# A change to a kernel

A Trainium2 kernel in raw Bass. Each change is traced through the code before it is run; then its result is given, and at the end why.

## The kernel

This version passes the check below. Parts that the changes do not touch are left out, as marked.

~~~python
from contextlib import ExitStack
import numpy as np
import concourse.bass as bass
from concourse import mybir
F32 = mybir.dt.float32
F32R = mybir.dt.float32r
BF16 = mybir.dt.bfloat16
F16 = mybir.dt.float16
FP8 = mybir.dt.float8e4
I32 = mybir.dt.int32
U32 = mybir.dt.uint32
ALU = mybir.AluOpType
ACT = mybir.ActivationFunctionType
AX = mybir.AxisListType
P = 128
NT = 8
D = 256
EPS = 1e-5
MAGIC = 12582912.0
HALF = 1536.0
MAGIC_HALF = MAGIC + 0x6600
FAR = -float(2.0 ** 100)
E7 = 64
CAP = 192
FIRST, LAST = 4, 62
LOWS = 5
ROW = 288
# ... lines 28 to 33 stand in the diff
WN = (("w1", 1408, 704 * 256), ("w3", 1408, 704 * 256), ("w2", 1536, 704 * 256), ("g2", 2048, 1 << 18),
      ("v2", 2048, 1 << 18), ("o2", 2048, 1 << 18))
def expert(n):
    shift = FIRST + E7 - LAST
    return n if n < FIRST else n + shift - FIRST if n < LAST else n - LAST + FIRST
class Count:
    def __init__(self, sem, base):
        self.sem, self.base = sem, base
    def at(self, n):
        return self.sem, self.base + n
class Signals:
    def __init__(self, nc, ctx):
        self.nc, self.ctx = nc, ctx
        self.sems, self.value = {}, {}
# ... lines 48 to 56 left out
class Room:
    def __init__(self, nc, at):
        self.nc, self.at = nc, at
# ... lines 60 to 72 left out
def memory(nc, ctx, m):
    m.B = [ctx.enter_context(nc.psum_tensor(f"bank{i}", [P, 512], F32)) for i in range(8)]
# ... lines 75 to 78 left out
    m.X = a("X", [P, NT, D])
    hn = a.at
    m.HN = a("HN", [P, NT, D])
    m.ident, m.ones, m.before = [a(n, [P, P]) for n in ("ident", "ones", "before")]
# ... lines 83 to 85 left out
    m.mv = a("mv", [P, NT, 2])
    m.ve, m.rs, m.sh, m.idf, m.segf = [a(n, [P, NT]) for n in ("ve", "rs", "sh", "idf", "segf")]
    m.zt = a("zt", [P, ROW])
    m.place = a("place", [P, NT])
# ... lines 90 to 96 stand in the diff
    m.rsum = a("rsum", [P, 12])
# ... lines 98 to 102 left out
    rest = a.at
    a = Room(nc, rest)
# ... lines 105 to 110 stand in the diff
    m.CN = a("CN", [P, NT, D])
    m.CT = a("CT", [P, 4, 2, D])
    after_context = a.at
    m.w0 = a("w0", [P, 3, 1536], F32R)
# ... lines 115 to 118 left out
    m.w0raw = a("w0raw", [P, 3, 1536])
    m.w0q = a("w0q", [P, 3, 1536], FP8)
    m.sl = [a(f"sl{i}", [P, 512]) for i in range(2)]
    m.u0 = [a(f"u0{i}", [P, 2, 512]) for i in range(2)]
    m.u0h, m.u0l = [[a(f"u0{n}{i}", [P, 2, 512], F32R) for i in range(2)] for n in "hl"]
# ... lines 124 to 128 left out
    m.hh, m.hl = [a("h" + n, [P, 4, 512], F32R) for n in "hl"]
# ... lines 130 to 177 left out
    a.at = al.at
# ... lines 179 to 182 left out
    m.iota = a("iota", [P, 256])
# ... lines 184 to 187 left out
    top = a.at
# ... lines 189 to 237 left out
    m.top7, m.fit7 = a("top7", [1, 1]), a("fit7", [1, 1], I32)
# ... lines 239 to 261 left out
    assert a.at <= top + 5120
    a = Room(nc, rest)
    m.rw7 = [a(f"rw7{i}", [P, NT, 2, D]) for i in range(2)]
    assert a.at <= rest + 7 * 5120
# ... lines 266 to 271 stand in the diff
    f.mx, f.mc, f.rc, f.dg, f.du = [al(f"{tag}x{i}", [P, NT]) for i in range(5)]
    f.hmx, f.hmc, f.hrc, f.dh = [al(f"{tag}y{i}", [P, NT]) for i in range(4)]
    f.xf = [ax(f"{tag}xf{i}", [P, D]) for i in range(3)]
# ... lines 275 to 282 left out
def mm3(T, out, lh, ll, rh, rl, first, last, **kw):
    T.matmul(out, lh, rh, start=first, stop=False, **kw)
    T.matmul(out, lh, rl, start=False, stop=False, **kw)
    return T.matmul(out, ll, rh, start=False, stop=last, **kw)
def low_half(a, n):
    return a.bitcast(BF16).rearrange("p (n two) -> p n two", two=2)[:, 0:n, 0]
class Norm:
    def __init__(self, nc, m, sig, turned=True, rows=None, width=1.0, shifted=0):
# ... lines 291 to 296 stand in the diff
    def vector_stats(self, t, x):
        V, m = self.nc.vector, self.m
        V.wait_ge(*x)
        V.bn_stats(m.st[:, t, :], m.X[:, t, :]).then_inc(self.bn.sem, 1)
        V.wait_ge(*self.bn.at(t + 1))
        V.bn_aggr(m.mv[:, t, :], m.st[:, t, :]).then_inc(self.mv.sem, 1)
    def vector_var(self, g):
        V, m = self.nc.vector, self.m
        p = slice(2 * g, 2 * g + 2)
        V.wait_ge(*self.mv.at(2 * g + 2))
        V.tensor_scalar(m.ve[:, p], m.mv[:, p, 1], EPS, self.width, ALU.add, ALU.mult).then_inc(self.var.sem, 1)
    def gpsimd_rstd(self, g):
        G, m = self.nc.gpsimd, self.m
        p = slice(2 * g, 2 * g + 2)
        G.wait_ge(*self.var.at(g + 1))
        G.tensor_tensor(m.rs[:, p], m.ve[:, p], m.neghalf[:], ALU.pow).then_inc(self.rstd.sem, 1)
    def vector_apply(self, g):
        V, m = self.nc.vector, self.m
        V.wait_ge(*self.rstd.at(g + 1))
# ... lines 316 to 321 stand in the diff
            G.wait_ge(*self.rstd.at(g + 1))
            G.tensor_scalar(m.sh[:, t:t + 1], m.mv[:, t, 0:1], m.rs[:, t:t + 1], -1.0, ALU.mult,
                            ALU.mult).then_inc(self.shift.sem, 1)
        for t in (2 * g, 2 * g + 1):
            G.wait_ge(*self.shift.at(t + 1))
            G.tensor_scalar(self.rows[:, t, :], m.X[:, t, :], m.rs[:, t:t + 1], m.sh[:, t:t + 1], ALU.mult,
# ... lines 328 to 334 stand in the diff
            for j in range(2):
                i = T.transpose(m.B[g % 2][:, c * 256 + j * 128:c * 256 + j * 128 + 128],
                                m.HN[:, 2 * g + j, c * 128:c * 128 + 128], m.ident[:])
        i.then_inc(self.tr.sem, 1)
    def scalar_high(self, g):
        A, m = self.nc.scalar, self.m
        A.wait_ge(*self.tr.at(g + 1))
        A.copy(m.HTh[:, :, 256 * g:256 * g + 256],
               m.B[g % 2][:].rearrange("p (c n) -> p c n", c=2)).then_inc(self.hth.sem, 1)
    def vector_low(self, g):
        V, m = self.nc.vector, self.m
        w = slice(256 * g, 256 * g + 256)
        V.wait_ge(*self.hth.at(g + 1))
        V.tensor_tensor(m.HTl[:, :, w], m.B[g % 2][:].rearrange("p (c n) -> p c n", c=2),
                        m.HTh[:, :, w].bitcast(F32), ALU.subtract).then_inc(self.htl.sem, 1)
    def vector_rest(self, x):
        self.vector_stats(7, x(7))
        self.vector_var(3)
        self.vector_low(2)
        self.vector_apply(3)
    def gpsimd(self):
# ... lines 356 to 364 stand in the diff
    def sync():
# ... lines 366 to 373 stand in the diff
            S.dma_start(m.w0raw[:, k, :], io["w0"][:, k, :]).then_inc(m.ld_w0[k].sem, 16)
# ... lines 375 to 377 left out
        S.wait_ge(*m.const.at(6))
        for e in range(expert(FIRST), E7, 8):
            n = min(8, E7 - e)
            S.dma_start(m.buf_in[e * CAP:(e + n) * CAP, :].rearrange("(p r) n -> p r n", r=2 * n),
                        m.zt[0:96, :].unsqueeze(1).to_broadcast([96, 2 * n, ROW])).then_inc(m.zeroed.sem, 16)
    def gpsimd():
        G, c = nc.gpsimd, m.const
        G.memset(m.ident[:], 0.0).then_inc(c.sem, 1)
        G.wait_ge(*c.at(1))
        G.affine_select(out=m.ident[:], in_=m.ident[:], compare_op=ALU.not_equal, fill=1.0, base=0,
                        pattern=[[-1, P]], channel_multiplier=1).then_inc(c.sem, 1)
        G.memset(m.neghalf[:], -0.5).then_inc(c.sem, 1)
        G.memset(m.ones[:], 1.0).then_inc(c.sem, 1)
        G.memset(m.zt[:, 0:BASE], 0.0).then_inc(c.sem, 1)
        G.memset(m.zt[:, BASE:ROW], float(NONE)).then_inc(c.sem, 1)
        G.iota(m.placei[:], pattern=[[2, NT]], base=0, channel_multiplier=2 * NT).then_inc(c.sem, 1)
        G.wait_ge(*c.at(7))
# ... lines 395 to 404 stand in the diff
    done = m.xfinal = lambda t: x.at(16 * (t // 4) + 12 + t % 4 + 1)
    nxt = m.next_norm = Norm(nc, m, sig)
    up, gate, hid, hidh, hidl, down = [sig(n, 16) for n in ("up", "gate", "hid", "hid_hi", "hid_lo", "down")]
    em = sig("token_masks", 8)
    m.cth, m.ctl = sig("ctxT_hi", 4), sig("ctxT_lo", 4)
    w0q, m.w0r = sig("w0_fp8", 3), sig("w0", 3)
    def bank(k, f):
        return 2 + (2 * k + f) % 4
    def tensor_up(k):
        n, e = divmod(k, 4)
        if e == 0:
            T.wait_ge(*norm.htl.at(2 * n + 2))
# ... lines 417 to 455 left out
                nxt.tensor_turn(1)
# ... lines 457 to 462 stand in the diff
                norm.scalar_high(1)
        for k in range(8):
            for f in range(2):
                A.wait_ge(*up.at(2 * k + f + 1))
                A.activation(m.sl[f][:], B[bank(k, f)][:], ACT.Silu).then_inc(gate.sem, 1)
                A.wait_ge(*hid.at(2 * k + f + 1))
                A.copy(m.u0h[k % 2][:, f, :], m.u0[k % 2][:, f, :]).then_inc(hidh.sem, 1)
# ... lines 470 to 472 left out
            if k in (1, 3, 5):
                A.wait_ge(*w0q.at(k // 2 + 1))
# ... lines 475 to 478 left out
    def vector_masks():
# ... lines 480 to 489 left out
    def vector_add(k, banks=(0, 1)):
# ... lines 491 to 502 left out
    def vector_stats(t):
        norm.vector_stats(t, m.ld_x[t // 2].at(16))
        if t % 2:
            norm.vector_var(t // 2)
# ... lines 507 to 557 left out
    def gpsimd():
        norm.gpsimd()
        for k in range(8):
            for f in range(2):
                G.wait_ge(*hidh.at(2 * k + f + 1))
                G.tensor_tensor(m.u0l[k % 2][:, f, :], m.u0[k % 2][:, f, :], m.u0h[k % 2][:, f, :].bitcast(F32),
                                ALU.subtract).then_inc(hidl.sem, 1)
# ... lines 565 to 571 stand in the diff
    norm = m.next_norm
    x = m.x = sig("x", 8)
    m.xfinal = lambda t: x.at(t + 1)
    done = m.xfinal
    m.norm = norm
    nxt = m.next_norm = Norm(nc, m, sig, False, width=32.0)
    up, gate, hid, hidh, hidl = [sig(n, 12) for n in ("up", "gate", "hid", "hid_hi", "hid_lo")]
    part, down, scaled = sig("down_part", 10), sig("down", 8), sig("down_scaled", 8)
# ... lines 580 to 586 stand in the diff
    down_bank = (0, 1, 6, 7)
    m.l0f_scaled = scaled
    def sync_load(k):
        name, cols, _ = WN[k]
# ... lines 591 to 597 stand in the diff
        S.dma_start(m.xraw[:], io["w4"]).then_inc(m.w4ld.sem, 16)
    def tensor_up(k):
        n, i6 = divmod(k, 6)
        bg, bu = 2 + 2 * (k % 2), 3 + 2 * (k % 2)
        if i6 == 0:
            T.wait_ge(*norm.htl.at(2 * n + 2))
        if k == 0:
            T.wait_ge(*m.w0r.at(3))
        if k >= 2:
            T.wait_ge(*hid.at(k - 1))
        c6 = slice(i6 * 128, i6 * 128 + 128)
        w = slice(n * 512, n * 512 + 512)
        for bank, wt in ((bg, gwv), (bu, uwv)):
# ... lines 611 to 633 left out
    def tensor():
        for k in range(15):
            if 1 <= k < 12:
                tensor_up(k)
            if k in (1, 2):
                norm.tensor_turn(k + 1)
            if k >= 3:
                tensor_down(k - 3)
    def scalar():
        A.wait_ge(*m.ld_scale.at(48))
        A.wait_ge(*m.ld_ctx.at(16))
        for k in range(12):
            A.wait_ge(*up.at(k + 1))
            A.activation(m.sg0[k % 2][:], B[2 + 2 * (k % 2)][:], ACT.Silu,
                         scale=m.gs[:, k % 6:k % 6 + 1]).then_inc(gate.sem, 1)
# ... lines 649 to 708 left out
    m.gpsimd_add, m.l0f_up = gpsimd_add, tensor_up
    return {"tensor": tensor, "scalar": scalar, "vector": vector, "gpsimd": gpsimd, "sync": sync}
def l1x(nc, io, m, sig):
    T, V, A, G, S, B = nc.tensor, nc.vector, nc.scalar, nc.gpsimd, nc.sync, m.B
    norm, prev = m.next_norm, m.xfinal
    x = m.x = sig("x", NT)
    done = m.xfinal = lambda t: x.at(t + 1)
    nxt = m.next_norm = Norm(nc, m, sig, False)
# ... lines 717 to 739 left out
        S.dma_start(m.iota[:], io["iota"].partition_broadcast(P)).then_inc(m.tabld.sem, 16)
# ... lines 741 to 786 left out
        t, heads = pair(k)
# ... lines 788 to 805 left out
        t, heads = pair(k)
# ... lines 807 to 877 left out
        t, heads = pair(k)
# ... lines 879 to 959 left out
    T, V, A, G, S, B = nc.tensor, nc.vector, nc.scalar, nc.gpsimd, nc.sync, m.B
    nh, nk = hid // 2, (hid + 127) // 128
    norm, prev = m.next_norm, m.xfinal
    x = m.x_of[hid] = sig("x", NT)
    done = m.xfinal = lambda t: x.at(t + 1)
    nxt = m.next_norm = Norm(nc, m, sig, shifted=6)
# ... lines 966 to 972 left out
    up, gate, hd = [sig(n, 2 * NT) for n in ("up", "gate", "hid_p" if bias else "hid")]
# ... lines 974 to 1017 left out
        pb, hl = B[6][:].bitcast(BF16), low_half(f.h[t % 3][:], hid)
# ... lines 1019 to 1048 left out
    def scalar_gate(t):
        if t % 2 == 0:
            A.wait_ge(*dg.at(t // 2 + 1))
        for c2 in range(2):
            A.wait_ge(*up.at(2 * t + c2 + 1))
            A.activation(f.sg[c2][:], B[2 + 2 * c2][:, 0:nh], ACT.Silu, scale=f.dg[:, t:t + 1]).then_inc(gate.sem, 1)
# ... lines 1055 to 1121 left out
    def vector_add(t):
        V.wait_ge(*dm.at(t + 1))
        V.wait_ge(*dh.at(t + 1))
        if bias:
            V.wait_ge(*xb.at(t + 1))
        V.scalar_tensor_tensor(m.X[:, t, :], B[7][:, 0:D], f.dh[:, t:t + 1], m.X[:, t, :], ALU.mult,
                               ALU.add).then_inc(x.sem, 1)
# ... lines 1129 to 1193 left out
    parts = {"tensor": tensor, "scalar": scalar, "vector": vector, "gpsimd": gpsimd}
# ... lines 1195 to 1198 left out
    T, V, A, G, S, B = nc.tensor, nc.vector, nc.scalar, nc.gpsimd, nc.sync, m.B
    norm, prev = m.next_norm, m.xfinal
    x = m.x = sig("x", NT)
    done = m.xfinal = lambda t: x.at(t + 1)
    nxt = m.next_norm = Norm(nc, m, sig, False)
# ... lines 1204 to 1406 left out
    A, G = nc.scalar, nc.gpsimd
    hi, m.axl_done = sig("w6_hi", 4), sig("w6_lo", 4)
    def scalar(k):
        if 3 <= k < 7:
            A.wait_ge(*m.w4ld.at(16))
            A.copy(m.axh[:, k - 3], m.xraw[:, k - 3]).then_inc(hi.sem, 1)
    def gpsimd(k):
        if 3 <= k < 7:
            G.wait_ge(*hi.at(k - 2))
            G.tensor_tensor(m.axl[:, k - 3], m.xraw[:, k - 3], m.axh[:, k - 3].bitcast(F32),
                            ALU.subtract).then_inc(m.axl_done.sem, 1)
        if k == 8:
            m.gpsimd_bias()
    return {"scalar": scalar, "gpsimd": gpsimd}
class Segments:
    def __init__(self, nc, m, sig):
        self.nc, self.m = nc, m
        self.seg = sig("segment", 4)
        self.turned, m.segments_checked = self.seg.at(2), self.seg.at(4)
    def vector(self):
        V, m, seg = self.nc.vector, self.m, self.seg
# ... lines 1428 to 1435 left out
    T, V, A, G, S, B = nc.tensor, nc.vector, nc.scalar, nc.gpsimd, nc.sync, m.B
# ... lines 1437 to 1440 left out
    rope, turned, added = sig("rope_keys", 2), sig("rope_turned", 2), sig("rope_added", 1)
    rows, m.rows_done = sig("value_rows", 1), sig("value_rows_sbuf", 1)
# ... lines 1443 to 1529 left out
    T, V, A, G, S, B = nc.tensor, nc.vector, nc.scalar, nc.gpsimd, nc.sync, m.B
# ... lines 1531 to 1534 left out
    rope, turned, added, roph = [sig(n, c) for n, c in (
        ("rope_keys", 4), ("rope_turned", 4), ("rope_added", 2), ("rope_hi", 4))]
    m.keys_done = sig("keys", 4)
    unit, rows, m.rows_done = sig("ident_fp32r", 1), sig("value_rows", 1), sig("value_rows_sbuf", 1)
# ... lines 1539 to 1657 left out
    T, V, A, G, B = nc.tensor, nc.vector, nc.scalar, nc.gpsimd, m.B
    norm, prev = m.next_norm, m.xfinal
    m.norm = norm
# ... lines 1661 to 1750 left out
    def gpsimd():
        norm.gpsimd_rstd(3)
        G.wait_ge(*norm.hn.at(8))
        gpsimd_rope_low()
    return {"tensor": tensor, "scalar": scalar, "vector": vector, "gpsimd": gpsimd}
def l3p_wide(nc, io, m, sig):
    T, V, A, G, B = nc.tensor, nc.vector, nc.scalar, nc.gpsimd, m.B
    norm, prev = m.next_norm, m.xfinal
    m.norm = norm
# ... lines 1760 to 1859 left out
    def gpsimd():
        norm.gpsimd_rstd(3)
        G.wait_ge(*norm.hn.at(8))
        gpsimd_rope_low()
    return {"tensor": tensor, "scalar": scalar, "vector": vector, "gpsimd": gpsimd}
def l3x(nc, io, m, sig):
    T, V, A, G, B = nc.tensor, nc.vector, nc.scalar, nc.gpsimd, m.B
    prev_norm = m.norm
    x = m.x = sig("x", NT)
    done = m.xfinal = lambda t: x.at(t + 1)
    m.next_norm = Norm(nc, m, sig, rows=m.row7[:, :, 0:D])
    r, w7 = m.router, m.weights = Router(nc, io, m, sig), Weights(nc, io, m, sig)
    done = m.xfinal
    bank = B[5]
# ... lines 1874 to 1887 left out
        S = nc.sync
# ... lines 1889 to 1927 left out
    def tensor_turn(k):
        T.wait_ge(*pn.at(k + 1))
        if k >= 1:
            T.wait_ge(*pt.at(k))
        for i in range(4):
            r = T.transpose(B[4][:, i * 128:i * 128 + 128], m.p6n[k % 5][:, i, :], m.ident[:])
        r.then_inc(tr.sem, 1)
# ... lines 1935 to 2089 left out
    T, V, A, G, B = nc.tensor, nc.vector, nc.scalar, nc.gpsimd, m.B
    prev_norm = m.norm
    x = m.x = sig("x", NT)
    done = m.xfinal = lambda t: x.at(t + 1)
    m.next_norm = Norm(nc, m, sig, rows=m.row7[:, :, 0:D])
    r, w7 = m.router, m.weights = Router(nc, io, m, sig), Weights(nc, io, m, sig)
    done = m.xfinal
    bank = B[0]
# ... lines 2098 to 2111 left out
        S = nc.sync
# ... lines 2113 to 2350 left out
class Weights:
    def __init__(self, nc, io, m, sig):
        self.nc, self.io, self.m = nc, io, m
        self.ld = [sig(f"load{s}", 16 * (E7 // 8)) for s in range(8)]
        self.hi = sig("w7_hi", E7)
        self.lo_v, self.lo_g = sig("w7_lo_v", E7 - FIRST), sig("w7_lo_g", FIRST)
# ... lines 2357 to 2367 left out
        S, m = self.nc.sync, self.m
# ... lines 2369 to 2371 left out
    def scalar_high(self, e):
        A, m = self.nc.scalar, self.m
        A.wait_ge(*self.ld[e % 8].at(16 * (e // 8 + 1)))
        A.copy(self.high(e)[:], self.whole(e)).then_inc(self.hi.sem, 1)
    def vector_low(self, e):
        V = self.nc.vector
        V.wait_ge(*self.hi.at(e + 1))
        V.tensor_tensor(self.low(e)[:], self.whole(e), self.high(e)[:].bitcast(F32),
                        ALU.subtract).then_inc(self.lo_v.sem, 1)
    def gpsimd_low(self, e):
        G = self.nc.gpsimd
        G.wait_ge(*self.hi.at(e + 1))
        G.tensor_tensor(self.low(e)[:], self.whole(e), self.high(e)[:].bitcast(F32),
                        ALU.subtract).then_inc(self.lo_g.sem, 1)
class Router:
    def __init__(self, nc, io, m, sig):
        self.nc, self.io, self.m = nc, io, m
        self.norm = m.next_norm
# ... lines 2390 to 2393 left out
        self.cnt, self.sl, self.s8, self.si = [sig(n, c) for n, c in (
            ("counts", 4), ("slots", 4), ("slots8", 8), ("slot_ids", 28))]
        self.total, self.top, m.fit = sig("counts", 1), sig("largest", 1), sig("fit", 1)
# ... lines 2397 to 2399 left out
        self.places = sig("places", 5)
    def sync(self):
        S, m = self.nc.sync, self.m
        S.dma_start(m.rg[:], self.io["rg"]).then_inc(self.rld.sem, 16)
        S.dma_start(m.base7[:], self.io["base"]).then_inc(self.bld.sem, 16)
    def gpsimd_small(self):
        G, m = self.nc.gpsimd, self.m
        G.tensor_copy(m.oneb[:], m.ones[:]).then_inc(self.small.sem, 1)
        G.tensor_copy(m.beforeb[:], m.before[:]).then_inc(self.small.sem, 1)
    def gpsimd_places(self):
        G, m, c = self.nc.gpsimd, self.m, self.places
        G.tensor_copy(m.row7[:, :, BASE:ROW], m.place[:].unsqueeze(2).to_broadcast([P, NT, ROW - BASE])).then_inc(
            c.sem, 1)
        G.iota(m.my7i[:], pattern=[[2 * CAP, (LAST - FIRST) // 2], [P, 3]], base=expert(FIRST) * CAP + 1,
               channel_multiplier=1).then_inc(c.sem, 1)
# ... lines 2415 to 2418 left out
    def vector_stats(self, g, x):
        for t in (2 * g, 2 * g + 1):
            self.norm.vector_stats(t, x(t))
        self.norm.vector_var(g)
    def tensor_turn(self, g, bank):
        T, m = self.nc.tensor, self.m
# ... lines 2425 to 2431 left out
        A, m = self.nc.scalar, self.m
# ... lines 2433 to 2435 left out
    def scalar_high(self, g):
        A, m = self.nc.scalar, self.m
        w = slice(256 * g, 256 * g + 256)
        A.wait_ge(*self.ht32.at(g + 1))
        A.copy(m.HTh[:, :, w], m.hT32[:, :, w]).then_inc(self.norm.hth.sem, 1)
    def vector_low(self, g):
        V, m = self.nc.vector, self.m
        w = slice(256 * g, 256 * g + 256)
        V.wait_ge(*self.norm.hth.at(g + 1))
        V.tensor_tensor(m.HTl[:, :, w], m.hT32[:, :, w], m.HTh[:, :, w].bitcast(F32), ALU.subtract).then_inc(
            self.norm.htl.sem, 1)
    def tensor_logits(self, g, bank):
        T, m = self.nc.tensor, self.m
# ... lines 2449 to 2458 left out
        V, m, p = self.nc.vector, self.m, slice(2 * g, 2 * g + 2)
# ... lines 2460 to 2472 left out
        T, m = self.nc.tensor, self.m
# ... lines 2474 to 2484 left out
    def tensor_total(self, bank):
        T, m = self.nc.tensor, self.m
        T.wait_ge(*self.sl.at(4))
        for t in range(NT):
# ... lines 2489 to 2495 stand in the diff
        V.wait_ge(*self.cnt.at(g + 1))
        V.tensor_tensor(m.sl7[:, p, :].rearrange("p m n -> p (m n)"), bank[:, 0:128],
                        m.mk7[:, 128 * g:128 * g + 128], ALU.mult).then_inc(self.sl.sem, 1)
        V.wait_ge(*self.sl.at(g + 1))
# ... lines 2500 to 2504 left out
        V, m, c = self.nc.vector, self.m, self.si
# ... lines 2506 to 2519 left out
        G, m = self.nc.gpsimd, self.m
# ... lines 2521 to 2530 left out
        G.indirect_dma_start(out=m.buf_in, out_offset=bass.IndirectOffsetOnAxis(ap=m.si7[:, t, j:j + 1], axis=0),
                             in_=m.row7[:, t, :], in_offset=None).then_inc(m.scattered.sem, 16)
# ... lines 2533 to 2536 left out
        A, m = self.nc.scalar, self.m
# ... lines 2538 to 2541 left out
        V, m = self.nc.vector, self.m
# ... lines 2543 to 2552 left out
        V, m = self.nc.vector, self.m
# ... lines 2554 to 2569 left out
        for t in (2 * g, 2 * g + 1):
            V.tensor_scalar(m.wt7[:, t, :], m.wt7[:, t, :], m.r7[:, t:t + 1], None, ALU.mult).then_inc(self.wt.sem, 1)
# ... lines 2572 to 2578 stand in the diff
    def __init__(self, nc, m, sig, runs, others=0):
        self.nc, self.m = nc, m
        self.up, self.gate, self.hid, self.hidh, self.hidl = [sig(n, runs + others) for n in (
            "up", "gate", "hid", "hid_hi", "hid_lo")]
        self.down = sig("down", 2 * runs + others)
# ... lines 2584 to 2599 left out
    def scalar(self, i, at):
        self.scalar_gate(i, at)
        self.scalar_high(i, at)
    def scalar_gate(self, i, at):
        A, m, n = self.nc.scalar, self.m, i % 2
        A.wait_ge(*self.up.at(at + 1))
        A.activation(m.sg7[n][:], m.B[self.up_banks(i)[0]][0:96, :], ACT.Silu).then_inc(self.gate.sem, 1)
    def scalar_high(self, i, at):
        A, m, n = self.nc.scalar, self.m, i % 2
        A.wait_ge(*self.hid.at(at + 1))
        A.copy(m.h7h[n][:], m.h7[n][:]).then_inc(self.hidh.sem, 1)
    def vector(self, i, at):
        self.vector_hidden(i, at)
        self.vector_low(i, at)
    def vector_hidden(self, i, at):
        V, m, n = self.nc.vector, self.m, i % 2
        V.wait_ge(*self.gate.at(at + 1))
        V.tensor_tensor(m.h7[n][:], m.B[self.up_banks(i)[1]][0:96, :], m.sg7[n][:], ALU.mult).then_inc(self.hid.sem, 1)
    def vector_low(self, i, at):
        V, m, n = self.nc.vector, self.m, i % 2
        V.wait_ge(*self.hidh.at(at + 1))
        V.tensor_tensor(m.h7l[n][:], m.h7[n][:], m.h7h[n][:].bitcast(F32), ALU.subtract).then_inc(self.hidl.sem, 1)
# ... lines 2622 to 2633 left out
    def vector_add(self, i, e, n, downs, x, before):
# ... lines 2635 to 2643 left out
def head(nc, io, m, sig):
# ... lines 2645 to 2653 left out
    def down(i):
# ... lines 2655 to 2727 left out
    def gpsimd():
        r.norm.gpsimd_rstd(3)
        for step in range(m.scatter_steps, 13):
            r.gpsimd_scatters(2, step)
        for i in range(16):
            r.gpsimd_scatter(3, i)
    return {"tensor": tensor, "scalar": scalar, "vector": vector, "gpsimd": gpsimd, "sync": sync}
def few(nc, io, m, sig):
# ... lines 2736 to 2741 left out
    up, gate, hid, hidh, hidl, down = dense.up, dense.gate, dense.hid, dense.hidh, dense.hidl, dense.down
# ... lines 2743 to 2757 left out
    def rows(buf, e):
# ... lines 2759 to 2864 left out
    def scalar_gate(s):
        n, w = part(s)
        A.wait_ge(*up.at(s + 1))
        A.activation(m.sg7[s % 3][:, 0:CAP], B[2 + s % 2][0:96, 0:CAP], ACT.Silu).then_inc(gate.sem, 1)
# ... lines 2869 to 2907 left out
    def vector_low(s):
        n, w = part(s)
        V.wait_ge(*hidh.at(s + 1))
        V.tensor_tensor(m.h7l[n][:, w], m.h7[n][:, w], m.h7h[n][:, w].bitcast(F32), ALU.subtract).then_inc(hidl.sem, 1)
# ... lines 2912 to 3039 left out
    def scalar():
        for k in range(runs):
            dense.scalar(k, k)
            if k % 2 and FIRST + 8 + k // 2 < E7:
                w7.scalar_high(FIRST + 8 + k // 2)
# ... lines 3045 to 3061 left out
def program(nc, io, ctx):
# ... lines 3063 to 3069 stand in the diff
    value = reached(dict(sig.value))
    with nc.If(fit == 1):
        for part in few(nc, io, m, sig).values():
            part()
    sig.value = {name: value.get(name, 0) for name in sig.sems}
    with nc.Else():
# ... lines 3076 to 3082 stand in the diff
    loads = FIRST + NW
# ... lines 3084 to 3088 left out
def again(nc, m, sig):
# ... lines 3090 to 3099 left out
    def leave(engine):
        def wait():
            engine.drain().then_inc(left.sem, 1)
            engine.wait_ge(*left.at(5))
# ... lines 3104 to 3112 stand in the diff
             prepare_stage(nc, io, m, sig), attend_stage(nc, io, m, sig), head(nc, io, m, sig)]
    for engine in ("sync", "gpsimd", "tensor", "scalar", "vector"):
        for part in parts:
            if engine in part:
# ... lines 3117 to 3128 left out
def layouts(i):
    a = {k: np.asarray(v) for k, v in i.items()}
    def rows(m, n=None):
# ... lines 3132 to 3166 left out
    up = a["L3_ffn_up_proj_w"].reshape(64, 2, P, 96).transpose(0, 2, 1, 3).reshape(64, P, 192)
    dn = np.concatenate([a["L3_ffn_down_proj_w"], np.zeros((64, 32, D), np.float32)], 1)
    z["w7"] = np.concatenate([gp, up, dn], 2)
    z["base"] = np.tile(np.arange(E7, dtype=np.float32) * CAP + 1, 2)[None]
# ... lines 3171 to 3186 left out
~~~

## The check

Each version is built for the chip and then run in the instruction-level simulator with its race detector on. The run must end, and the outputs must be finite and agree with the reference within bounds. A version can fail by a data race, a semaphore race, a deadlock, NaN or inf, wrong values, a read of memory that it has not written, or a refusal by the build. The simulator fills memory that was never written with NaN and refuses most reads of bytes that still belong to an earlier tile.

## Change 1, to the kernel above

~~~diff
--- before.py
+++ after.py
@@ -28,6 +28,7 @@
 S8, W8, BASE = D, D + 8, D + 16
 NONE = 8 * 1024
 NEAR, BAD = 128, 1024.0
+FEW = 128
 RSC = float(1.0 / np.sqrt(np.float32(32)))
 SC4 = 1.0 / 16.0
 SC6 = float(np.float32(1.0) / np.sqrt(np.float32(192)))
@@ -90,7 +91,7 @@
     m.placei = a("placei", [P, NT], I32)
     m.ids, m.seg = a("ids", [P, NT], I32), a("seg", [P, NT], I32)
     m.ge, m.em = a("ge", [P, 3, NT]), a("em", [P, 4, NT])
-    m.bad = m.ge[:, 0:2, :]
+    m.bad = a("bad", [P, 3, NT])
     m.HTh, m.HTl = [a("HT" + n, [P, 2, 1024], F32R) for n in "hl"]
     after_turned = a.at
     m.CTh, m.CTl = [a("CT" + n, [P, 4, 2, D], F32R) for n in "hl"]
@@ -105,6 +106,7 @@
     m.CNh, m.CNl = [a("CN" + n, [P, NT, D], F32R) for n in "hl"]
     m.ax_at = (a.at, a.at + 8192)
     m.axh, m.axl = [a("x2" + n, [P, 4, 2 * D], F32R) for n in "hl"]
+    compact_memory(nc, m, rest, a.at)
     second = a.at
     m.xraw = a("xraw", [P, 4, 2 * D])
     context = a.at
@@ -266,6 +268,19 @@
     a = Room(nc, rest + NW * 5120 + 12 * 2048)
     m.rw7.append(Room(nc, a.at + NX * 3 * ROW * 4)("rw72", [P, NT, 2, D]))
     m.rw7.append(a("rw73", [P, NT, 2, D]))
+def compact_memory(nc, m, at, end):
+    a = Room(nc, at)
+    m.pick, m.pickT = a("pick", [P, NT, FEW]), a("pickT", [FEW, NT, P])
+    m.seq, m.seqi = a("seq", [P, FEW]), a("seqi", [P, FEW], I32)
+    m.own, m.owni = a("own", [P, 1]), a("owni", [P, 1], I32)
+    m.rank24, m.rank, m.nth = a("rank24", [P, 3, NT]), a("rank", [P, NT]), a("nth", [P, NT])
+    m.tot24 = a("tot24", [3 * NT, 1])
+    m.under, m.emc = a("under", [P, 3]), a("emc", [P, 2])
+    m.xch, m.xcl = [a("xc" + n, [P, 2, FEW], F32R) for n in "hl"]
+    m.slc, m.uc = a("slc", [P, 3, 2, FEW]), a("uc", [P, 3, 2, FEW])
+    m.uch, m.ucl = [a("uc" + n, [P, 3, 2, FEW], F32R) for n in "hl"]
+    m.yc = [a(f"yc{i}", [FEW, D]) for i in range(3)]
+    assert a.at <= end
 def ffn_memory(a, ax, ag, al, tag, hid, bias):
     f = Mem()
     nh, nk = hid // 2, (hid + 127) // 128
@@ -291,6 +306,7 @@
         self.nc, self.m, self.width = nc, m, width
         self.rows = m.HN if rows is None else rows
         self.bn, self.mv, self.hn = sig("bn", NT), sig("meanvar", NT), sig("normed", NT)
+        self.late = None
         self.var, self.rstd, self.shift = sig("var", 4), sig("rstd", 4), sig("shift", shifted)
         if turned:
             self.tr, self.hth, self.htl = sig("normed_T", 4), sig("normed_T_hi", 4), sig("normed_T_lo", 4)
@@ -316,6 +332,20 @@
         for t in (2 * g, 2 * g + 1):
             V.tensor_scalar(self.rows[:, t, :], m.X[:, t, :], m.mv[:, t, 0:1], m.rs[:, t:t + 1],
                             ALU.subtract, ALU.mult).then_inc(self.hn.sem, 1)
+    def applied(self, g):
+        return self.late.at(2 * g - 2) if self.late and g >= 2 else self.hn.at(2 * g + 2)
+    def gpsimd_shift(self, g):
+        G, m = self.nc.gpsimd, self.m
+        for t in (2 * g, 2 * g + 1):
+            G.wait_ge(*self.rstd.at(g + 1))
+            G.tensor_scalar(m.sh[:, t:t + 1], m.mv[:, t, 0:1], m.rs[:, t:t + 1], -1.0, ALU.mult,
+                            ALU.mult).then_inc(self.shift.sem, 1)
+    def scalar_apply(self, g):
+        A, m = self.nc.scalar, self.m
+        A.wait_ge(*self.shift.at(2 * g - 2))
+        for t in (2 * g, 2 * g + 1):
+            A.activation(self.rows[:, t, :], m.X[:, t, :], ACT.Identity, scale=m.rs[:, t:t + 1],
+                         bias=m.sh[:, t:t + 1]).then_inc(self.late.sem, 1)
     def gpsimd_apply(self, g):
         G, m = self.nc.gpsimd, self.m
         for t in (2 * g, 2 * g + 1):
@@ -328,7 +358,7 @@
                             ALU.add).then_inc(self.hn.sem, 1)
     def tensor_turn(self, g):
         T, m = self.nc.tensor, self.m
-        T.wait_ge(*self.hn.at(2 * g + 2))
+        T.wait_ge(*self.applied(g))
         if g >= 2:
             T.wait_ge(*self.htl.at(g - 1))
         for c in range(2):
@@ -356,9 +386,10 @@
         for g in range(4):
             self.gpsimd_rstd(g)
 def begin(nc, io, m, sig):
-    m.const = sig("consts", 10)
+    m.const = sig("consts", 14)
     m.ld_x = [sig(f"load{g}", 16) for g in range(4)]
     m.ld_ctxT, m.ld_ids, m.ld_ctx, m.ld_seg = [sig(f"load{i}", 16) for i in range(4, 8)]
+    m.ld_ctxT3 = sig("ld_rows4", 16)
     m.ld_w0 = [sig(f"load{k}", 16) for k in range(8, 11)]
     m.ld_scale = sig("load11", 48)
     m.zeroed = sig("slots_zeroed", 16 * 8)
@@ -366,8 +397,11 @@
         S = nc.sync
         for g in range(4):
             S.dma_start(m.X[:, 2 * g:2 * g + 2, :], io["x"][:, 2 * g:2 * g + 2, :]).then_inc(m.ld_x[g].sem, 16)
-        S.dma_start(m.CT[:], io["ctxT"]).then_inc(m.ld_ctxT.sem, 16)
-        S.dma_start(m.ids[:], io["ids"]).then_inc(m.ld_ids.sem, 16)
+            if g == 0:
+                S.dma_start(m.ids[:], io["ids"]).then_inc(m.ld_ids.sem, 16)
+            if g == 1:
+                S.dma_start(m.CT[:, 3], io["ctxT"][:, 3]).then_inc(m.ld_ctxT3.sem, 16)
+        S.dma_start(m.CT[:, 0:3], io["ctxT"][:, 0:3]).then_inc(m.ld_ctxT.sem, 16)
         S.dma_start(m.CN[:], io["ctx"]).then_inc(m.ld_ctx.sem, 16)
         S.dma_start(m.seg[:], io["seg"]).then_inc(m.ld_seg.sem, 16)
         for k in range(3):
@@ -395,10 +429,341 @@
         G.tensor_copy(m.place[:], m.placei[:]).then_inc(c.sem, 1)
         G.affine_select(out=m.before[:], in_=m.ones[:], compare_op=ALU.is_ge, fill=0.0, base=-1,
                         pattern=[[1, P]], channel_multiplier=-1).then_inc(c.sem, 1)
+        G.iota(m.seqi[:], pattern=[[1, FEW]], base=0, channel_multiplier=0).then_inc(c.sem, 1)
+        G.iota(m.owni[:], pattern=[[1, 1]], base=0, channel_multiplier=1).then_inc(c.sem, 1)
+        G.wait_ge(*c.at(11))
+        G.tensor_copy(m.seq[:], m.seqi[:]).then_inc(c.sem, 1)
+        G.tensor_copy(m.own[:], m.owni[:]).then_inc(c.sem, 1)
         G.tensor_copy(m.identb[:], m.ident[:]).then_inc(c.sem, 1)
-        G.wait_ge(*c.at(10))
+        G.wait_ge(*c.at(14))
     return {"sync": sync, "gpsimd": gpsimd}
 def l0x(nc, io, m, sig):
+    T, V, A, G, B = nc.tensor, nc.vector, nc.scalar, nc.gpsimd, m.B
+    norm = m.norm = Norm(nc, m, sig, shifted=4)
+    norm.late = sig("normed_hi", 4)
+    x = m.x = sig("x", 16)
+    done = m.xfinal = lambda t: x.at(4 + 4 * (t // 4) + t + 1)
+    nxt = m.next_norm = Norm(nc, m, sig)
+    up, gate, hid, hidh, hidl, down = [sig(n, c) for n, c in (
+        ("up", 4), ("gate", 4), ("hid", 4), ("hid_hi", 4), ("hid_lo", 4), ("down", 4))]
+    ge, em, few = sig("segment", 4), sig("token_masks", 4), sig("places", 9)
+    totals, ranks, pick = sig("counts", 1), sig("slots", 1), sig("chosen", NT)
+    turned, turnedc = sig("value_rows", 2), sig("value_rows_sbuf", 2)
+    rows, rowh, rowl = sig("normed_T_f32", 1), sig("latents_hi", 1), sig("latents_lo", 1)
+    upc, gatec, hidc, hidch, hidcl, downc = [sig(n, 2) for n in (
+        "scores", "exps", "masked", "heads_hi", "heads_lo", "heads")]
+    own, spread = sig("heads_out", 3), sig("down_part", 4)
+    m.cth, m.ctl = sig("ctxT_hi", 4), sig("ctxT_lo", 4)
+    w0q, m.w0r = sig("w0_fp8", 3), sig("w0", 3)
+    order = (3, 0, 1, 2)
+    def em24():
+        return m.em[:, 0:3, :].rearrange("p e t -> p (e t)")
+    def tensor_ranks():
+        T.wait_ge(*em.at(4))
+        T.matmul(B[7][0:3 * NT, 0:1], em24(), m.ones[:, 0:1], start=True, stop=True).then_inc(totals.sem, 1)
+        T.wait_ge(*few.at(1))
+        T.matmul(B[7][:, 32:32 + 3 * NT], m.before[:], em24(), start=True, stop=False)
+        T.matmul(B[7][:, 32:32 + 3 * NT], m.tot24[:].to_broadcast([3 * NT, P]), m.before[0:3 * NT, 0:3 * NT],
+                 start=False, stop=True)
+        T.matmul(B[7][:, 64:64 + 3 * NT], m.tot24[:].to_broadcast([3 * NT, P]), m.before[0:3 * NT, 1:1 + 3 * NT],
+                 start=True, stop=True).then_inc(ranks.sem, 1)
+    def tensor_rows():
+        for c in range(2):
+            for t in range(NT):
+                if c == 0:
+                    T.wait_ge(*pick.at(t + 1))
+                i = T.matmul(B[6][:, c * FEW:c * FEW + FEW], m.HN[:, t, c * 128:c * 128 + 128], m.pick[:, t, :],
+                             start=(t == 0), stop=(t == NT - 1))
+        i.then_inc(rows.sem, 1)
+    def tensor_pick_turn(h):
+        if h:
+            T.wait_ge(*turnedc.at(1))
+        else:
+            T.wait_ge(*few.at(9))
+        for i in range(4):
+            r = T.transpose(B[7][:, i * 128:i * 128 + 128], m.pick[:, 4 * h + i, :], m.ident[:])
+        r.then_inc(turned.sem, 1)
+    def tensor_up(n):
+        T.wait_ge(*norm.htl.at(2 * n + 2))
+        T.wait_ge(*m.ctl.at(1))
+        for f in range(2):
+            for c in range(2):
+                i = mm3(T, B[2 + 2 * n + f][:], m.CTh[:, 3, c, f * 128:f * 128 + 128],
+                        m.CTl[:, 3, c, f * 128:f * 128 + 128], m.HTh[:, c, n * 512:n * 512 + 512],
+                        m.HTl[:, c, n * 512:n * 512 + 512], c == 0, c == 1)
+            i.then_inc(up.sem, 1)
+    def few_bank(e):
+        return B[2 + e // 2][:, e % 2 * 256:e % 2 * 256 + 256].rearrange("p (f n) -> p f n", f=2)
+    def tensor_up_few(part):
+        if part == 0:
+            T.wait_ge(*rowl.at(1))
+            T.wait_ge(*hid.at(2))
+        for e in ((0, 1), (2,))[part]:
+            T.wait_ge(*m.ctl.at(e + 2))
+            for f in range(2):
+                for c in range(2):
+                    i = mm3(T, few_bank(e)[:, f, :], m.CTh[:, e, c, f * 128:f * 128 + 128],
+                            m.CTl[:, e, c, f * 128:f * 128 + 128], m.xch[:, c, :], m.xcl[:, c, :], c == 0, c == 1)
+        i.then_inc(upc.sem, 1)
+    def few_out(e):
+        return B[7][:, e * 256:e * 256 + 256] if e < 2 else B[6][:, 0:256]
+    def tensor_down_few(part):
+        T.wait_ge(*hidcl.at(part + 1))
+        if part == 0:
+            T.wait_ge(*turnedc.at(2))
+        for e in ((0, 1), (2,))[part]:
+            for f in range(2):
+                i = mm3(T, few_out(e), m.uch[:, e, f, :], m.ucl[:, e, f, :], m.CTh[:, e, f, :], m.CTl[:, e, f, :],
+                        f == 0, f == 1)
+        i.then_inc(downc.sem, 1)
+    def tensor_down(n):
+        T.wait_ge(*hidl.at(2 * n + 2))
+        if n == 0:
+            T.wait_ge(*norm.htl.at(4))
+        for j in range(2):
+            b = 4 * n + j
+            for i2 in range(2):
+                q = (2 * j + i2) * 128
+                for f in range(2):
+                    i = mm3(T, B[b][:, i2 * 256:i2 * 256 + 256], m.u0h[n][:, f, q:q + 128], m.u0l[n][:, f, q:q + 128],
+                            m.CTh[:, 3, f, :], m.CTl[:, 3, f, :], f == 0, f == 1)
+            i.then_inc(down.sem, 1)
+    def spread_bank(t):
+        return B[(2, 3, 6, 7)[t // 2]][:, t % 2 * 256:t % 2 * 256 + 256]
+    def tensor_spread(n):
+        if n == 0:
+            T.wait_ge(*own.at(3))
+        for t in range(4 * n, 4 * n + 4):
+            i = T.matmul(spread_bank(t), m.pickT[:, t, :], m.yc[2][:], start=True, stop=True)
+            if t % 2:
+                i.then_inc(spread.sem, 1)
+    def tensor():
+        T.wait_ge(*m.const.at(14))
+        tensor_ranks()
+        norm.tensor_turn(0)
+        norm.tensor_turn(1)
+        norm.tensor_turn(2)
+        norm.tensor_turn(3)
+        tensor_rows()
+        tensor_up(0)
+        tensor_pick_turn(0)
+        tensor_up_few(0)
+        tensor_up_few(1)
+        tensor_pick_turn(1)
+        tensor_up(1)
+        tensor_down_few(0)
+        tensor_down_few(1)
+        tensor_down(0)
+        tensor_spread(0)
+        tensor_down(1)
+        tensor_spread(1)
+        nxt.tensor_turn(0)
+        nxt.tensor_turn(1)
+        m.l0f_up(0)
+        T.wait_ge(*x.at(12))
+    def scalar_context(k):
+        if k == 0:
+            A.wait_ge(*m.ld_ctxT3.at(16))
+        if k == 1:
+            A.wait_ge(*m.ld_ctxT.at(16))
+        A.copy(m.CTh[:, order[k]], m.CT[:, order[k]]).then_inc(m.cth.sem, 1)
+    def scalar_gate(n):
+        for f in range(2):
+            A.wait_ge(*up.at(2 * n + f + 1))
+            if n:
+                A.wait_ge(*hid.at(f + 1))
+            A.activation(m.sl[f][:], B[2 + 2 * n + f][:], ACT.Silu).then_inc(gate.sem, 1)
+    def scalar_high(n):
+        for f in range(2):
+            A.wait_ge(*hid.at(2 * n + f + 1))
+            A.copy(m.u0h[n][:, f, :], m.u0[n][:, f, :]).then_inc(hidh.sem, 1)
+    def part_of(part):
+        return (slice(0, 2), slice(2, 3))[part]
+    def few_banks(part):
+        return B[2 + part][:, 0:(512, 256)[part]].rearrange("p (e f n) -> p e f n", f=2, n=FEW)
+    def scalar_gate_few(part):
+        A.wait_ge(*upc.at(part + 1))
+        A.activation(m.slc[:, part_of(part)], few_banks(part), ACT.Silu).then_inc(gatec.sem, 1)
+    def scalar_high_few(part):
+        A.wait_ge(*hidc.at(part + 1))
+        A.copy(m.uch[:, part_of(part)], m.uc[:, part_of(part)]).then_inc(hidch.sem, 1)
+    def scalar_pick(h):
+        A.wait_ge(*turned.at(h + 1))
+        A.copy(m.pickT[:, 4 * h:4 * h + 4, :], B[7][:].rearrange("p (t n) -> p t n", t=4)).then_inc(turnedc.sem, 1)
+    def scalar_w0(k):
+        A.wait_ge(*w0q.at(k + 1))
+        A.copy(m.w0[:, k, :], m.w0q[:, k, :]).then_inc(m.w0r.sem, 1)
+    def scalar():
+        scalar_context(0)
+        norm.scalar_high(0)
+        norm.scalar_high(1)
+        norm.scalar_apply(2)
+        norm.scalar_apply(3)
+        norm.scalar_high(2)
+        norm.scalar_high(3)
+        for k in range(1, 4):
+            scalar_context(k)
+        A.wait_ge(*rows.at(1))
+        A.copy(m.xch[:], B[6][:, 0:2 * FEW].rearrange("p (c n) -> p c n", c=2)).then_inc(rowh.sem, 1)
+        scalar_gate(0)
+        scalar_pick(0)
+        scalar_high(0)
+        scalar_gate_few(0)
+        scalar_gate_few(1)
+        scalar_high_few(0)
+        scalar_high_few(1)
+        scalar_pick(1)
+        scalar_gate(1)
+        scalar_high(1)
+        for k in range(3):
+            scalar_w0(k)
+        nxt.scalar_high(0)
+        nxt.scalar_high(1)
+    def vector_masks():
+        V.wait_ge(*m.ld_ids.at(16))
+        V.tensor_copy(m.idf[:], m.ids[:]).then_inc(ge.sem, 1)
+        V.wait_ge(*ge.at(1))
+        for k in range(3):
+            V.tensor_scalar(m.ge[:, k, :], m.idf[:], 3125.0 * (k + 1), None, ALU.is_ge).then_inc(ge.sem, 1)
+        V.wait_ge(*ge.at(4))
+        V.tensor_scalar(m.em[:, 0, :], m.ge[:, 0, :], -1.0, 1.0, ALU.mult, ALU.add).then_inc(em.sem, 1)
+        V.tensor_tensor(m.em[:, 1, :], m.ge[:, 0, :], m.ge[:, 1, :], ALU.subtract).then_inc(em.sem, 1)
+        V.tensor_tensor(m.em[:, 2, :], m.ge[:, 1, :], m.ge[:, 2, :], ALU.subtract).then_inc(em.sem, 1)
+        V.tensor_copy(m.em[:, 3, :], m.ge[:, 2, :]).then_inc(em.sem, 1)
+    def vector_totals():
+        V.wait_ge(*totals.at(1))
+        V.tensor_copy(m.tot24[:], B[7][0:3 * NT, 0:1]).then_inc(few.sem, 1)
+    def vector_ranks():
+        V.wait_ge(*ranks.at(1))
+        V.tensor_tensor(m.rank24[:].rearrange("p e t -> p (e t)"), B[7][:, 32:32 + 3 * NT], em24(),
+                        ALU.mult).then_inc(few.sem, 1)
+        V.wait_ge(*few.at(2))
+        V.reduce_sum(m.rank[:], m.rank24[:].rearrange("p e t -> p t e"), AX.X).then_inc(few.sem, 1)
+        V.wait_ge(*few.at(3))
+        V.scalar_tensor_tensor(m.nth[:], m.em[:, 3, :], 2.0 * FEW, m.rank[:], ALU.mult, ALU.add).then_inc(few.sem, 1)
+    def vector_owners():
+        ends = B[7][:, 64:64 + 3 * NT].rearrange("p (e t) -> p e t", t=NT)[:, :, NT - 1]
+        V.tensor_scalar(m.under[:], ends, m.own[:, 0:1], None, ALU.is_gt).then_inc(few.sem, 1)
+        V.tensor_scalar(m.bad[:, 2, :], B[7][:, 63 + 3 * NT:64 + 3 * NT].to_broadcast([P, NT]), float(FEW), BAD, ALU.is_gt,
+                        ALU.mult).then_inc(few.sem, 1)
+        V.wait_ge(*few.at(5))
+        V.tensor_tensor(m.emc[:], m.under[:, 1:3], m.under[:, 0:2], ALU.subtract).then_inc(few.sem, 1)
+    def vector_stats(t):
+        norm.vector_stats(t, m.ld_x[t // 2].at(16))
+        if t % 2:
+            norm.vector_var(t // 2)
+    def vector_hidden(n):
+        for f in range(2):
+            V.wait_ge(*gate.at(2 * n + f + 1))
+            V.tensor_tensor(m.u0[n][:, f, :], B[2 + 2 * n + f][:], m.sl[f][:], ALU.mult).then_inc(hid.sem, 1)
+    def vector_hidden_few(part):
+        V.wait_ge(*gatec.at(part + 1))
+        V.tensor_tensor(m.uc[:, part_of(part)], few_banks(part), m.slc[:, part_of(part)], ALU.mult).then_inc(hidc.sem, 1)
+    def vector_low_few(part):
+        V.wait_ge(*hidch.at(part + 1))
+        V.tensor_tensor(m.ucl[:, part_of(part)], m.uc[:, part_of(part)], m.uch[:, part_of(part)].bitcast(F32),
+                        ALU.subtract).then_inc(hidcl.sem, 1)
+    def vector_w0(k):
+        V.wait_ge(*m.ld_w0[k].at(16))
+        V.tensor_copy(m.w0q[:, k, :], m.w0raw[:, k, :], saturate=False).then_inc(w0q.sem, 1)
+    def vector_out_few():
+        V.wait_ge(*downc.at(1))
+        V.tensor_scalar(m.yc[0][:], few_out(0), m.under[:, 0:1], None, ALU.mult).then_inc(own.sem, 1)
+        V.wait_ge(*own.at(1))
+        V.scalar_tensor_tensor(m.yc[1][:], few_out(1), m.emc[:, 0:1], m.yc[0][:], ALU.mult, ALU.add).then_inc(own.sem, 1)
+        V.wait_ge(*own.at(2))
+        V.wait_ge(*downc.at(2))
+        V.scalar_tensor_tensor(m.yc[2][:], few_out(2), m.emc[:, 1:2], m.yc[1][:], ALU.mult, ALU.add).then_inc(own.sem, 1)
+    def vector_add(n):
+        for j in range(2):
+            V.wait_ge(*down.at(2 * n + j + 1))
+            for i2 in range(2):
+                t = 4 * n + 2 * j + i2
+                V.scalar_tensor_tensor(m.X[:, t, :], B[4 * n + j][:, i2 * 256:i2 * 256 + 256], m.em[:, 3, t:t + 1],
+                                       m.X[:, t, :], ALU.mult, ALU.add).then_inc(x.sem, 1)
+    def vector_add_few(g):
+        V.wait_ge(*spread.at(g + 1))
+        for t in (2 * g, 2 * g + 1):
+            V.wait_ge(*x.at(t + 1 + 4 * (t // 4)))
+            V.tensor_tensor(m.X[:, t, :], spread_bank(t), m.X[:, t, :], ALU.add).then_inc(x.sem, 1)
+    def vector_next(g):
+        for t in (2 * g, 2 * g + 1):
+            nxt.vector_stats(t, done(t))
+        nxt.vector_var(g)
+    def vector():
+        vector_stats(0)
+        vector_masks()
+        vector_stats(1)
+        vector_totals()
+        vector_stats(2)
+        vector_stats(3)
+        norm.vector_apply(0)
+        vector_ranks()
+        vector_stats(4)
+        vector_stats(5)
+        norm.vector_apply(1)
+        norm.vector_low(0)
+        vector_stats(6)
+        vector_stats(7)
+        norm.vector_low(1)
+        vector_owners()
+        norm.vector_low(2)
+        norm.vector_low(3)
+        V.wait_ge(*rowh.at(1))
+        V.tensor_tensor(m.xcl[:], B[6][:, 0:2 * FEW].rearrange("p (c n) -> p c n", c=2), m.xch[:].bitcast(F32),
+                        ALU.subtract).then_inc(rowl.sem, 1)
+        vector_hidden(0)
+        vector_w0(0)
+        vector_hidden_few(0)
+        vector_hidden_few(1)
+        vector_low_few(0)
+        vector_low_few(1)
+        vector_hidden(1)
+        vector_w0(1)
+        vector_w0(2)
+        vector_out_few()
+        vector_add(0)
+        vector_add_few(0)
+        vector_next(0)
+        vector_add_few(1)
+        vector_next(1)
+        nxt.vector_apply(0)
+        nxt.vector_apply(1)
+        vector_add(1)
+        nxt.vector_low(0)
+        nxt.vector_low(1)
+        for g in range(2, 4):
+            vector_add_few(g)
+            vector_next(g)
+    def gpsimd_context(k):
+        e = order[k]
+        G.wait_ge(*m.cth.at(k + 1))
+        G.tensor_tensor(m.CTl[:, e], m.CT[:, e], m.CTh[:, e].bitcast(F32), ALU.subtract).then_inc(m.ctl.sem, 1)
+    def gpsimd_low(n):
+        for f in range(2):
+            G.wait_ge(*hidh.at(2 * n + f + 1))
+            G.tensor_tensor(m.u0l[n][:, f, :], m.u0[n][:, f, :], m.u0h[n][:, f, :].bitcast(F32),
+                            ALU.subtract).then_inc(hidl.sem, 1)
+    def gpsimd():
+        norm.gpsimd_rstd(0)
+        gpsimd_context(0)
+        norm.gpsimd_rstd(1)
+        norm.gpsimd_rstd(2)
+        norm.gpsimd_shift(2)
+        norm.gpsimd_rstd(3)
+        norm.gpsimd_shift(3)
+        G.wait_ge(*few.at(4))
+        for t in range(NT):
+            G.tensor_scalar(m.pick[:, t, :], m.seq[:], m.nth[:, t:t + 1], None, ALU.is_equal).then_inc(pick.sem, 1)
+        for k in range(1, 4):
+            gpsimd_context(k)
+        gpsimd_low(0)
+        gpsimd_low(1)
+        nxt.gpsimd_rstd(0)
+        nxt.gpsimd_rstd(1)
+    m.l0x_over = x.at(16)
+    return {"tensor": tensor, "scalar": scalar, "vector": vector, "gpsimd": gpsimd}
+def l0x_wide(nc, io, m, sig):
     T, V, A, G, B = nc.tensor, nc.vector, nc.scalar, nc.gpsimd, m.B
     norm = m.norm = Norm(nc, m, sig)
     x = m.x = sig("x", 32)
@@ -457,6 +822,7 @@
     def scalar():
         norm.scalar_high(0)
         A.wait_ge(*m.ld_ctxT.at(16))
+        A.wait_ge(*m.ld_ctxT3.at(16))
         for e in range(4):
             A.copy(m.CTh[:, e], m.CT[:, e]).then_inc(m.cth.sem, 1)
             if e == 0:
@@ -565,7 +931,7 @@
             if k == 5:
                 nxt.gpsimd_rstd(0)
                 nxt.gpsimd_rstd(1)
-    m.l0x_hidl = hidl
+    m.l0x_over = hidl.at(16)
     return {"tensor": tensor, "scalar": scalar, "vector": vector, "gpsimd": gpsimd}
 def l0f(nc, io, m, sig):
     T, V, A, G, S, B = nc.tensor, nc.vector, nc.scalar, nc.gpsimd, nc.sync, m.B
@@ -580,7 +946,7 @@
     m.cnh, m.cnl = sig("ctx_hi", NT), sig("ctx_lo", NT)
     m.rawld = [sig(f"load{i}", 32) for i in range(3)]
     m.w4ld = sig("load4", 16)
-    hidl_before = m.l0x_hidl
+    before = m.l0x_over
     gwv = m.w0[:, 0, :].rearrange("p (c m) -> p c m", c=2)
     uwv = m.w0[:, 1, :].rearrange("p (c m) -> p c m", c=2)
     dwv = m.w0[:, 2, :].rearrange("p (c m) -> p c m", c=6)
@@ -591,7 +957,7 @@
         S.dma_start(m.raw[k % 3][:, 0:cols], io[name]).then_inc(m.rawld[k % 3].sem, 16)
     m.sync_load = sync_load
     def sync():
-        S.wait_ge(*hidl_before.at(16))
+        S.wait_ge(*before)
         S.wait_ge(*m.w0r.at(3))
         for k in range(3):
             sync_load(k)
@@ -2489,7 +2855,7 @@
             T.matmul(bank[0:1, 0:64], m.oneb[:, 0:1], m.mk7[:, t * 64:t * 64 + 64], start=(t == 0),
                      stop=(t == NT - 1))
         T.wait_ge(*m.segments_checked)
-        T.matmul(bank[0:1, 64:64 + 2 * NT], m.ones[:, 0:1], m.bad.rearrange("p a t -> p (a t)"), start=True,
+        T.matmul(bank[0:1, 64:64 + 3 * NT], m.ones[:, 0:1], m.bad.rearrange("p a t -> p (a t)"), start=True,
                  stop=True).then_inc(self.total.sem, 1)
     def vector_slots(self, g, bank):
         V, m, p = self.nc.vector, self.m, slice(2 * g, 2 * g + 2)
@@ -2572,7 +2938,7 @@
     def vector_fit(self, bank):
         V, m = self.nc.vector, self.m
         V.wait_ge(*self.total.at(1))
-        V.reduce_max(m.top7[:], bank[0:1, 0:64 + 2 * NT], AX.X).then_inc(self.top.sem, 1)
+        V.reduce_max(m.top7[:], bank[0:1, 0:64 + 3 * NT], AX.X).then_inc(self.top.sem, 1)
         V.wait_ge(*self.top.at(1))
         V.tensor_scalar(m.fit7[:], m.top7[:], float(CAP), None, ALU.is_le).then_inc(m.fit.sem, 1)
 class Dense:
@@ -3063,7 +3429,7 @@
     m, sig = Mem(), Signals(nc, ctx)
     memory(nc, ctx, m)
     m.slots_used = True
-    stages(nc, io, m, sig, keys, l3p, l3x)
+    stages(nc, io, m, sig, l0x, keys, l3p, l3x)
     for engine in (nc.scalar, nc.gpsimd, nc.tensor, nc.sync, nc.vector):
         engine.wait_ge(*m.fit.at(1))
     fit = nc.values_load(m.fit7[0:1, 0:1], min_val=0, max_val=1)
@@ -3076,7 +3442,7 @@
         for part in again(nc, m, sig).values():
             part()
         m.slots_used = False
-        stages(nc, io, m, sig, keys_wide, l3p_wide, l3x_wide)
+        stages(nc, io, m, sig, l0x_wide, keys_wide, l3p_wide, l3x_wide)
         for part in every(nc, io, m, sig).values():
             part()
 def reached(value):
@@ -3104,9 +3470,9 @@
         return wait
     return {"sync": sync, "gpsimd": leave(nc.gpsimd), "tensor": leave(nc.tensor), "scalar": leave(nc.scalar),
             "vector": leave(nc.vector)}
-def stages(nc, io, m, sig, key_stage, prepare_stage, attend_stage):
+def stages(nc, io, m, sig, expert_stage, key_stage, prepare_stage, attend_stage):
     m.x_of, m.ahead = {}, {}
-    parts = [begin(nc, io, m, sig), l0x(nc, io, m, sig), l0f(nc, io, m, sig), l1x(nc, io, m, sig),
+    parts = [begin(nc, io, m, sig), expert_stage(nc, io, m, sig), l0f(nc, io, m, sig), l1x(nc, io, m, sig),
              bitffn(nc, io, m, sig, m.f1, 704, ("w1", "w3", "w2"), (0, 1, 2), 7, False, l2w(nc, io, m, sig)),
              l2x(nc, io, m, sig),
              bitffn(nc, io, m, sig, m.f2, 1024, ("g2", "v2", "o2"), (3, 4, 5), 6, True, key_stage(nc, io, m, sig)),
~~~

### Trace

1. Hunks in order.
- `FEW = 128`.
- `m.bad` becomes its own `[P, 3, NT]` tensor instead of a view of `m.ge`.
- `compact_memory` is laid at `rest`, over `CNh`, `CNl`, `axh`, `axl`.
- `Norm` gains `late`, `applied`, `gpsimd_shift`, `scalar_apply`; `tensor_turn` waits on `applied(g)`.
- `begin`: `consts` 10 to 14, new tiles `seq` and `own`, `ctxT` load split in two, `ids` load moved.
- New `l0x` (banks 0 to 7, many semaphores); the old one becomes `l0x_wide` with an added wait on `ld_ctxT3`.
- `l0x_hidl` becomes `l0x_over`.
- `tensor_total` and `vector_fit` go to 3 * NT columns.
- `stages` takes `expert_stage`.

2. Compact space. Per partition: `pick` 4096, `pickT` 4096, `seq` and `seqi` 1024, the small tiles under 1 KiB even with some padding, `xch` and `xcl` 2048, `slc` and `uc` 6144, `uch` and `ucl` 6144, `yc` 3072. That is about 27 KiB. The room is `CNh` 8192 + `CNl` 8192 + `axh` 8192 + `axl` 8192 = 32 KiB. The assertion `a.at <= end` holds.

3. `consts`. The increments in gpsimd order are: `ident` memset 1, select 2, `neghalf` 3, `ones` 4, `zt` 5 and 6, `placei` 7, `place` 8, `before` 9, `seqi` 10, `owni` 11, `seq` 12, `own` 13, `identb` 14. The wait `c.at(11)` covers both iotas, and `G.wait_ge(*c.at(14))` matches. The sync wait `const.at(6)` still follows the `zt` memsets.

4. `vector_masks`. `segment`: `idf` 1, then three comparisons to 4; declared 4. `token_masks`: four increments, declared 4. `tensor_ranks` waits `em.at(4)`. Consistent.

5. Bank 7 at the start. The tensor engine writes rows 0 to 23 of column 0 and increments `totals`. `vector_totals` copies them to `tot24` and raises `few` to 1. The tensor engine waits `few.at(1)` before writing columns 32 to 55 and 64 to 87, so PE write and Vector read do not meet. The column 64 group's `start=True` clears the bits of the bank, but the column 32 group is already complete, and the Trainium skill's PSUM page says only bits are cleared, not data. `vector_ranks` waits `ranks.at(1)`. That place is sound.

6. `vector_owners` reads `m.own`. No direct wait on `consts` stands there, but the tensor engine waited `const.at(14)` before the `ranks` matmul and the Vector engine waited `ranks`, which orders it.

7. Who next writes bank 7? `tensor_pick_turn(0)`, after `T.wait_ge(*few.at(9))`. Is 9 reached? The increments of `few.sem`, counted by hand:
- `vector_totals`: `tot24` copy, 1.
- `vector_ranks`: `rank24` 2, `rank` 3, `nth` 4.
- `vector_owners`: `under` 5, `bad` 6, `emc` 7.
No loop surrounds any of them, and `vector()` calls each function once. The inner waits `few.at(2)`, `few.at(3)`, `few.at(5)` and the gpsimd `few.at(4)` agree with this numbering. So the value stops at 7, two below the wait.

8. Could another user of the name supply two more? `few = sig("places", 9)` shares its name with `Router.places = sig("places", 5)`, whose increments come from `gpsimd_places` in a later stage. The gpsimd queue is in program order: before leaving `l0x` it must pass `gpsimd_low(0)` and `gpsimd_low(1)`. The second waits `hidh.at(3)`, which needs `hid.at(3)`, `gate.at(3)` and `up.at(3)`. `up` 3 comes from `tensor_up(1)`, issued after `tensor_pick_turn(0)` on the tensor queue. The tensor queue is blocked at the wait, so gpsimd never reaches the later increments. The body of `Signals` is left out, but `Count.at` returns `base + n`, and `l0x` is the first printed user of the name in the first pass.

9. Do the engines reach that wait, or does something fail earlier? `tensor_turn(0)` and `(1)` wait `hn.at(2)` and `hn.at(4)`, supplied by `vector_apply(0)` and `(1)`. `tensor_turn(2)` waits `htl.at(1)` and `late.at(2)`; `scalar_apply(2)` waits `shift.at(2)` from `gpsimd_shift(2)`. `tensor_turn(3)` waits `late.at(4)` and `htl.at(2)`. All have suppliers. `tensor_rows` waits `pick` 1 to 8, which gpsimd gives after `few.at(4)`. `tensor_up(0)` waits `htl.at(2)` and `ctl.at(1)`, the latter from `gpsimd_context(0)`. Nothing blocks, and banks 6, 2 and 3 are fresh there. `scalar_apply` and `pick` read tiles written under waited semaphores. Then the tensor queue stands at `few.at(9)`.

10. A second count. `self.hn = sig("normed", NT)` declares 8, but `l0x` raises it only in `vector_apply(0)` and `(1)`, that is 4 times; groups 2 and 3 raise `late`. If the unseen `Signals` adds declared counts to the base, `nxt.hn.at(2)` asks for 10 while `nxt.vector_apply(0)` and `(1)` reach at most 8. That would be another stall in `nxt.tensor_turn(0)`, later than step 7 and dependent on lines left out.

11. Remaining counts: `shift` 4, `late` 4, `x` 16 with `done(7)` = 16, `own` 3, `spread` 4, `down` 4, `turned` 2. These agree. Is `bad[:, 2]` written before `tensor_total`? On the first pass `vector_owners` writes it, and on the second those bytes already hold finite values; rows 0 and 1 belong to `Segments`, whose lines are partly left out.

12. Weighing. The certain fault on every schedule is the wait for 9 on a semaphore raised 7 times. The tensor queue stops at `tensor_pick_turn(0)`, Scalar stops at `scalar_pick(0)` waiting `turned`, and Vector and gpsimd follow. No earlier race or unwritten read was found. The forecast is a hang in the first stage.

Verdict before the run: it deadlocks (chance of passing: 4 in 100).

### Result

The version deadlocked.

~~~text
DeadlockException: Deadlock detected!
simulate(): machine quiescent with 43 timeline(s) still parked — deadlock:
  core 0 I-1460: parked on SemWait { wait: SyncWait { sync_type: semaphore, id: 134, ant_name: Some("places"), wait_mode: sem_ge_imm, wait_value: Some(9), wait_reg: None }, receive_overhead_ns: 29 }
  core 0 I-495: parked on SemWait { wait: SyncWait { sync_type: semaphore, id: 125, ant_name: Some("x"), wait_mode: sem_ge_imm, wait_value: Some(16), wait_reg: None }, receive_overhead_ns: 0 }
  core 0 I-5012: parked on SemWait { wait: SyncWait { sync_type: semaphore, id: 138, ant_name: Some("value_rows"), wait_mode: sem_ge_imm, wait_value: Some(1), wait_reg: None }, receive_overhead_ns: 8 }
[cut]
~~~

## Trying a fix

Step 7 already found this: tensor parks at `T.wait_ge(*few.at(9))` on `places`, which reaches 7. The parked `value_rows` 1 and `x` 16 follow from it; the list is cut. The repair needs wait and declaration at 7, and step 10's `normed` shortfall mended too.

~~~diff
--- before.py
+++ after.py
@@ -307,5 +307,4 @@
         self.rows = m.HN if rows is None else rows
         self.bn, self.mv, self.hn = sig("bn", NT), sig("meanvar", NT), sig("normed", NT)
-        self.late = None
         self.var, self.rstd, self.shift = sig("var", 4), sig("rstd", 4), sig("shift", shifted)
         if turned:
@@ -334,5 +333,5 @@
                             ALU.subtract, ALU.mult).then_inc(self.hn.sem, 1)
     def applied(self, g):
-        return self.late.at(2 * g - 2) if self.late and g >= 2 else self.hn.at(2 * g + 2)
+        return self.hn.at(2 * g + 2)
     def gpsimd_shift(self, g):
         G, m = self.nc.gpsimd, self.m
@@ -346,5 +345,5 @@
         for t in (2 * g, 2 * g + 1):
             A.activation(self.rows[:, t, :], m.X[:, t, :], ACT.Identity, scale=m.rs[:, t:t + 1],
-                         bias=m.sh[:, t:t + 1]).then_inc(self.late.sem, 1)
+                         bias=m.sh[:, t:t + 1]).then_inc(self.hn.sem, 1)
     def gpsimd_apply(self, g):
         G, m = self.nc.gpsimd, self.m
@@ -441,5 +440,4 @@
     T, V, A, G, B = nc.tensor, nc.vector, nc.scalar, nc.gpsimd, m.B
     norm = m.norm = Norm(nc, m, sig, shifted=4)
-    norm.late = sig("normed_hi", 4)
     x = m.x = sig("x", 16)
     done = m.xfinal = lambda t: x.at(4 + 4 * (t // 4) + t + 1)
@@ -447,5 +445,5 @@
     up, gate, hid, hidh, hidl, down = [sig(n, c) for n, c in (
         ("up", 4), ("gate", 4), ("hid", 4), ("hid_hi", 4), ("hid_lo", 4), ("down", 4))]
-    ge, em, few = sig("segment", 4), sig("token_masks", 4), sig("places", 9)
+    ge, em, few = sig("segment", 4), sig("token_masks", 4), sig("places", 7)
     totals, ranks, pick = sig("counts", 1), sig("slots", 1), sig("chosen", NT)
     turned, turnedc = sig("value_rows", 2), sig("value_rows_sbuf", 2)
@@ -480,5 +478,5 @@
             T.wait_ge(*turnedc.at(1))
         else:
-            T.wait_ge(*few.at(9))
+            T.wait_ge(*few.at(7))
         for i in range(4):
             r = T.transpose(B[7][:, i * 128:i * 128 + 128], m.pick[:, 4 * h + i, :], m.ident[:])
~~~

At 7 all Vector reads of bank 7 are complete, and the later `places` base is exact. Scalar now gives `normed` 5 to 8. Its `scalar_high(1)` waits for the second turn, so these increments follow the tensor waits for 2 and 4 and do not race. That `Signals` adds declared counts is likely. The main risk is a fault the hang hid, such as left-out lines of `l0f` reusing compact tiles. A pass is somewhat likely. Chance of passing: 66 in 100.

The patched version passed the check.

The run confirms that the stage gets past `few.at(7)` and that nothing behind the hang fails; the patched version was not run on a chip. It cures the fault and keeps the change, but gives up the separate `late` count. No run tested `sig("places", 7)` or the move of Scalar's increments to `normed` alone, so neither is proven necessary; both rest on a guess at the left-out body of `Signals`.

## Why change 1 failed

A `wait_ge` above the total amount of the increments that can ever precede it never ends; the rule comes from the code and the message. Before the change no expert stage used this semaphore in the printed lines, so no such wait stood between the tensor queue and its transposes. The last increment follows the last reads of bank 7 by `vector_owners`, so the lower wait still guards the bank. A chip would hang as well (not run): the Trainium skill's page on debugging hangs names unsatisfiable semaphore waits as a cause.

The trace in hindsight. The forecast was right. Step 7 decided it, and step 8 rightly excludes the later `places` user, since the gpsimd queue cannot get past `gpsimd_low`.

Steps 2, 3 and 11 hold where recounted: about 27 KiB against 32 KiB, `consts` 14, `x` 16.

The printed wait value settles that the base of `places` is 0. Step 10 rested on the unseen body of `Signals`: 8 declared, 4 raised, a wait for 10 against 8. The failing run stopped before that wait, and the patched version raises `normed` 8 times, so that stall stays unshown.

To carry over. When a stage is rewritten with its own semaphores, count the `then_inc` calls on each one by hand, and compare the total with the declared count and the largest value waited for.
